# A change to a kernel

A Trainium2 kernel in raw Bass. Each change is traced through the code before it is run; then its result is given, and at the end why.

## The inputs

From the reference program:

~~~python
kernel_name = 'mk_seq_postln_d2_jaxref_r8_6d39f1'
~~~

The reference program's inputs, by name, type and shape:

~~~text
L0_attn_x: float32 [4, 256, 256]
L0_attn_norm1_w: float32 [256]
L0_attn_left_W: float32 [256, 256]
L0_attn_left_b: float32 [256]
L0_attn_right_W: float32 [256, 256]
L0_attn_right_b: float32 [256]
L0_attn_conv_w: float32 [4, 256]
L0_attn_conv_b: float32 [256]
L0_attn_ga_W: float32 [256, 256]
L0_attn_ga_b: float32 [256]
L0_attn_gx_W: float32 [256, 256]
L0_attn_gx_b: float32 [256]
L0_attn_a_param: float32 [256]
L0_attn_out_W: float32 [256, 256]
L0_attn_out_b: float32 [256]
L0_attn_norm2_w: float32 [256]
L0_attn_up1_W: float32 [256, 768]
L0_attn_up1_b: float32 [768]
L0_attn_up2_W: float32 [256, 768]
L0_attn_up2_b: float32 [768]
L0_attn_down_W: float32 [768, 256]
L0_attn_down_b: float32 [256]
L0_ffn_W_up: float32 [1024, 256]
L0_ffn_W_gate: float32 [1024, 256]
L0_ffn_W_down: float32 [256, 1024]
L1_attn_W_Q: float32 [16, 256, 16]
L1_attn_W_K: float32 [16, 256, 16]
L1_attn_W_V: float32 [16, 256, 16]
L1_attn_W_G: float32 [256, 256]
L1_attn_W_O: float32 [256, 256]
L1_attn_gn_weight: float32 [256]
L1_attn_gn_bias: float32 [256]
L1_ffn_factors: float32 [8, 256, 256]
L1_ffn_bias: float32 [256]
~~~

## The kernel

This version passes the check below. Parts that the changes do not touch are left out, as marked.

~~~python
import numpy as np
import concourse.bass as bass
from concourse import mybir
from contextlib import ExitStack
B, S, D = 4, 256, 256
P = 128
NT, NC = S // P, D // P
F, E = 768, 1024
H, DH = 16, 16
CH = 64
SLOT = 2 * DH
QUADS = H // 4
RANK = 8
BANKS = 8
EPS_RMS, EPS_Q, EPS_LN = 1e-8, 1e-8, 1e-5
C_RGLRU = 8.0
VECTORS, _at = {}, 0
for _name, _n in (("norm1_w", 2), ("left_b", 2), ("right_b", 2), ("conv_w", 8), ("conv_b", 2),
                  ("ga_b", 2), ("gx_b", 2), ("a_param", 2), ("norm2_w", 2), ("up1_b", 6),
                  ("up2_b", 6), ("gn_w", 2), ("gn_b", 2)):
    VECTORS[_name] = _at
    _at += _n
N_VECTORS = _at
LOADS, _at = [], 0
for _name, _n in (("rg", 4 * 512), ("out_down", 512 + 6 * 256), ("up_k0", 2 * F), ("up_k1", 2 * F),
                  ("ffn_up", 2 * E), ("ffn_gate", 2 * E), ("ffn_down", 2 * E),
                  ("qkvg", 4 * 512), ("factors0", 2048), ("factors1", 2048), ("o", 512)):
    LOADS.append((_name, _at, _n))
    _at += _n
N_WEIGHTS = _at
# ... lines 31 to 37 stand in the diff
    ("conv", 8), ("conv_split", 8), ("left_right", 6), ("xn_T", 2), ("norm_x0", 1), ("square_x0", 0),
]
# ... lines 40 to 51 stand in the diff
    "mlp": [(k, j) for j in range(F // 256) for k in ("up1", "up2")],
    "down": [("down",)], "x2_T": [("x2_T",)],
    "ffn": [(k, j) for j in range(E // 256) for k in ("fup", "fgate")],
    "ffn_down": [("ffn_down",)], "x3_T": [("x3_T",)],
    "qkv": [("qk", 0), ("qk", 1), ("v",), ("gate",)],
    "qk_T": [("qk_T", 0), ("qk_T", 1), ("kv", 0), ("kv", 1)],
    "scores": [("sc", t, c) for t in range(NT) for c in range(NC)] + [("y", 0), ("y", 1)],
    "y_T": [("y_T",)], "yn_T": [("yn_T",)], "o": [("o",)], "x4_T": [("x4_T",)],
    "f": [("f",)], "quant": [("absum",)],
}
def number_groups():
    order = []
    for (stage, b) in walk({s: s for s in GROUPS}):
        order += [(key[0], b, *key[1:]) for key in GROUPS[stage]]
    return {key: n for n, key in enumerate(order)}
def build(nc, x_dram, vec_dram, row_dram, early_dram, table_dram, w_dram, out_dram):
# ... lines 68 to 71 left out
    with ctx:
        def sb(name, shape, dt=fp32, scope=None):
            return (scope or ctx).enter_context(nc.sbuf_tensor(name, shape, dt))
        def sem(name):
            return ctx.enter_context(nc.semaphore(name))
        x0 = sb("x0", [P, B, NT, D])
        x0o = sb("x0o", [P, B, NT, D])
        x1 = sb("x1", [P, B, NT, D])
        xh = sb("xh", [P, B, NC, S], fp32r)
        xl = sb("xl", [P, B, NC, S], fp32r)
        staging = [sb(f"staging{i}", [P, 2048]) for i in range(2)]
# ... lines 83 to 89 left out
        causal, head_rows = masks[:, 0:CH], masks[:, 3 * CH:3 * CH + 8]
# ... lines 91 to 93 left out
        stats = sb("stats", [P, B, NT, 6])
        mv = sb("mv", [P, B, NT, 2])
        ssq = sb("ssq", [P, B, NT])
        rs = sb("rs", [P, B, NT])
        rse = sb("rse", [P, B, NT])
        neg_half = sb("neg_half", [P, NT * H])
# ... lines 100 to 105 left out
        vmean = sb("vmean", [P, NC, H])
        ysum = sb("ysum", [P, B, NT, H])
        yrs = sb("yrs", [P, B, NT, H])
        square_out = sb("square_out", [P, 2, 256], mybir.dt.bfloat16)
        abs_out = sb("abs_out", [P, 512], mybir.dt.bfloat16)
        yse = sb("yse", [P, NT * H])
# ... lines 112 to 115 left out
        qz = [sb(f"qz{i}", [P, H, P], fp32, r1) for i in range(2)]
        vpad = sb("vpad", [P, 2, NT, H * SLOT], fp32, r1)
        probs = sb("probs", [P, 4, 8 * CH], fp32, r1)
        state_b = sb("state_b", [P, 2, NC, 8 * SLOT], fp32, r1)
        with ExitStack() as r2:
            left = sb("left", [P, B, NC, S], fp32, r2)
            r_gate = sb("r_gate", [P, B, NC, S], fp32, r2)
            i_gate = sb("i_gate", [P, B, NC, S], fp32, r2)
            decay = sb("decay", [P, B, NC, S], fp32, r2)
# ... lines 125 to 138 left out
        qkT = sb("qkT", [P, 4, 4, P], fp32, r2)
# ... lines 140 to 143 left out
        gate = sb("gate", [P, B, NC, S], fp32, r2)
# ... lines 145 to 156 left out
        x_loaded = [sem(f"x_loaded{b}") for b in range(B)]
        vec_loaded, rows_loaded = sem("vec_loaded"), sem("rows_loaded")
        early_loaded, tables_loaded, masks_loaded = sem("early_loaded"), sem("tables_loaded"), sem("masks_loaded")
        raw_loaded = [sem(f"raw_loaded{i}") for i in range(2)]
        filled = sem("filled")
        drained = [sem(f"drained{k}") for k in range(BANKS)]
        half_ready = sem("half_ready")
        pads_ready = sem("pads_ready")
        squares_ready = sem("squares_ready")
        var_ready, rs_ready = sem("var_ready"), sem("rs_ready")
        act_chain = sem("act_chain")
        for_names = ("stats_ready", "quant_step", "vmean_ready", "centred", "softplus_step", "rse_ready",
                     "yse_ready", "pool_hi", "fsum_step")
        (stats_ready, quant_step, vmean_ready, centred, softplus_step, rse_ready, yse_ready, pool_hi,
         fsum_step) = (sem(x) for x in for_names)
        normed = sem("normed")
        hi_ready = sem("hi_ready")
        w_hi, w_lo = sem("w_hi"), sem("w_lo")
        w_ready_p = sem("w_ready_p")
        softplus_a, softplus_d = sem("softplus_a"), sem("softplus_d")
        absums_ready = sem("absums_ready")
        scales_ready, above_ready, ternary_ready = sem("scales_ready"), sem("above_ready"), sem("ternary_ready")
        xo_ready, xs_part, xs_ready, x4b_ready = sem("xo_ready"), sem("xs_part"), sem("xs_ready"), sem("x4b_ready")
        conv_begun, conv_step, conv_ready, conv_hi, conv_lo = (
            sem(x) for x in ("conv_begun", "conv_step", "conv_ready", "conv_hi", "conv_lo"))
        gated_x, decay_ready, tanh_ready, a2_ready, mult2_ready = (
            sem("gated_x"), sem("decay_ready"), sem("tanh_ready"), sem("a2_ready"), sem("mult2_ready"))
        mult_ready, scan_step, lr_ready, lr_hi, lr_lo = (
            sem("mult_ready"), sem("scan_step"), sem("lr_ready"), sem("lr_hi"), sem("lr_lo"))
# ... lines 186 to 191 stand in the diff
        out_stored = [sem(f"out_stored{b}") for b in range(B)]
        def bank(*key):
            return banks[number[key] % BANKS]
        def wait_filled(eng, *key):
            eng.wait_ge(filled, number[key] + 1)
        def wait_drained(eng, *key):
            eng.wait_ge(drained[number[key] % BANKS], number[key] // BANKS + 1)
        def drains(instruction, *key):
            instruction.then_inc(drained[number[key] % BANKS], 1)
        def v(name, c=0, n=1):
            return vec[:, VECTORS[name] + c:VECTORS[name] + c + n]
        def raw_wait(eng, name):
            n = LOAD[name]
            eng.wait_ge(raw_loaded[n % 2], 16 * (n // 2 + 1))
            return staging[n % 2]
        hi_count = {}
        for stage, b in walk({s: s for s in ("xn_T", "x1_T", "x2_T", "x3_T", "x4_T")}):
            hi_count[stage, b] = len(hi_count) + 1
        def hidden_key(n):
            return ("up2", n // 3, n % 3) if n < 3 * B else ("fgate", (n - 3 * B) // 4, (n - 3 * B) % 4)
        weight_count = {}
        for stage, n in walk({s: s for s in ("prep_rg", "prep_out", "prep_up", "prep_down", "prep_qkvg")}):
            weight_count[stage, n] = len(weight_count) + 1
        pool_count = {}
        for stage, n in walk({s: s for s in ("prep_f", "prep_o")}):
# ... lines 217 to 219 left out
        for stage, b in walk({s: s for s in ("square_x0", "out", "down", "ffn_down", "o", "f")}):
            rs_count[stage, b] = len(rs_count) + 1
        ln_count = {}
        for stage, b in walk({s: s for s in ("down", "ffn_down", "o", "f")}):
            ln_count[stage, b] = len(ln_count) + 1
        normed_count = {}
        for stage, b in walk({s: s for s in ("norm_x0", "norm_x1", "norm_x2", "norm_x3", "norm_x4")}):
            normed_count[stage, b] = len(normed_count) + 1
        def slots(ap):
            if len(ap.shape) == 2:
                return ap[:, :].rearrange("p (c h a s) -> p c h a s", c=NC, a=2, s=DH)
            return ap[:, :, :].rearrange("p c (h a s) -> p c h a s", a=2, s=DH)
        own_head = head_rows[:, None, :, None].to_broadcast([P, NC, 8, DH])
        block = ctx.enter_context(nc.Block())
        @block.sync
        def _(sp_eng):
            e = sp_eng
            last_use = [(w_lo, weight_count["prep_rg", 3]),
                        (w_lo, max(weight_count["prep_out", 0], weight_count["prep_down", 0])),
                        (w_lo, weight_count["prep_up", 0]), (w_lo, weight_count["prep_up", 1])]
            last_use += [(ternary_ready, n + 1) for n in range(3)]
            last_use += [(w_lo, weight_count["prep_qkvg", 0]), (fsum_step, 4)]
            e.dma_start(early[:, :], early_dram).then_inc(early_loaded, 16)
# ... lines 243 to 252 stand in the diff
                e.wait_ge(*last_use[n - 2])
                e.dma_start(staging[n % 2][:, 0:cols], w_dram[:, at:at + cols]).then_inc(raw_loaded[n % 2], 16)
                if n == 4:
                    e.dma_start(rope[:, :, :, :], table_dram[:, 0:4 * 2 * D]).then_inc(tables_loaded, 16)
                    e.dma_start(masks[:, :], table_dram[:, 4 * 2 * D:]).then_inc(masks_loaded, 16)
            for b in range(B):
                e.wait_ge(out_ready, b + 1)
                e.dma_start(out_dram[:, b], x0o[:, b]).then_inc(out_stored[b], 16)
            for b in range(B):
                e.wait_ge(out_stored[b], 16)
        @block.tensor
        def _(pe):
            def open_bank(*key):
                n = number[key]
# ... lines 267 to 269 left out
            def split_product(out, stationary, moving, first=True):
# ... lines 271 to 276 left out
                terms += [(sh, mh) for (sh, _), (mh, _) in zip(stationary, moving)]
# ... lines 278 to 300 left out
            def turn(stage, source):
                def work(b):
# ... lines 303 to 309 left out
                return work
# ... lines 311 to 354 left out
            def ffn_down(b):
                if b == 0:
                    pe.wait_ge(ternary_ready, 3)
                pe.wait_ge(hid_lo, 3 * B + 4 * (b + 1))
                tm_product(("ffn_down", b), lambda k: (hh[:, b % 2, k, :], hl[:, b % 2, k, :]), E // P,
                           lambda k: (q_down[:, k, :], None))
            def qkv(b):
                wait_drained(pe, "x3_T", b)
# ... lines 363 to 374 left out
            def qk_T(b):
                for t in range(NT):
                    i = NT * b + t
                    pe.wait_ge(qk_ready, i + 1)
                    dst = open_bank("qk_T", b, t)
                    for c in range(4):
                        last = nc.tensor.transpose(dst[:, c * P:(c + 1) * P], qk[:, i % 4, c * P:(c + 1) * P], ident)
                    last.then_inc(filled, 1)
                wait_drained(pe, "v", b)
                for t in range(NT):
                    dst = open_bank("kv", b, t)
                    for c in range(NC):
                        last = nc.tensor.matmul(dst[:, c * 256:(c + 1) * 256],
                                                qk[:, (NT * b + t) % 4, D + c * P:D + (c + 1) * P],
                                                vpad[:, b % 2, t, c * 256:(c + 1) * 256], start=(c == 0), stop=True,
                                                skip_group_check=True)
                    last.then_inc(filled, 1)
            def scores(b):
# ... lines 393 to 398 stand in the diff
                            part = slice(a * CH, (a + 1) * CH)
                            last = nc.tensor.matmul(dst[part, :], qkT[:, i % 4, 2 + c, part], qz[i % 2][:, 8 * c:8 * c + 8, part],
                                                    start=True, stop=True, skip_group_check=True)
                        last.then_inc(filled, 1)
                for t in range(NT):
                    i = NT * b + t
                    dst = open_bank("y", b, t)
                    pe.wait_ge(state_ready, 2 * b + t + 1)
                    for q in range(QUADS):
                        half = slice((q % 2) * P, (q % 2 + 1) * P)
                        for a, state in ((0, state_a), (1, state_b[:, t])):
                            if t == 0 and a == 0:
                                continue
                            nc.tensor.matmul(dst[:, q * CH:(q + 1) * CH], state[:, q // 2, half],
                                             qkT[:, i % 4, q // 2, a * CH:(a + 1) * CH],
                                             start=(q == 0 and a == 1 - t), stop=False, skip_group_check=True)
                    for q in range(QUADS):
                        wait_drained(pe, "sc", b, t, q // 2)
# ... lines 417 to 423 left out
            def y_T(b):
                dst = open_bank("y_T", b)
                for t in range(NT):
                    wait_drained(pe, "y", b, t)
                    for q in range(QUADS):
                        at = t * D + q * 4 * DH
                        for a in range(2):
                            last = nc.tensor.matmul(dst[a * CH:(a + 1) * CH, at:at + 4 * DH], ys[:, (NT * b + t) % 2, q, :],
# ... lines 432 to 453 left out
            for work, b in walk({
# ... lines 455 to 457 left out
                    "x3_T": turn("x3_T", ("norm_x3", x0)), "qkv": qkv, "qk_T": qk_T, "scores": scores,
                    "y_T": y_T, "yn_T": yn_T, "o": o, "x4_T": turn("x4_T", ("norm_x4", x1)), "f": f}):
                work(b)
        @block.scalar
        def _(act_eng):
            e = act_eng
            A = nc.scalar.activation
            def square_x0(b):
                e.wait_ge(x_loaded[b], 16)
                for t in range(NT):
                    if NT * b + t >= 2:
                        e.wait_ge(squares_ready, NT * b + t - 1)
                    A(square_out[:, t, :], x0[:, b, t, :], ACT.Square, accum_out=ssq[:, b, t:t + 1]).then_inc(squares_ready, 1)
            def turned(stage):
                def work(b):
                    wait_filled(e, stage, b)
                    A(xh[:, b], bank(stage, b)[:, :], ACT.Copy).then_inc(hi_ready, 1)
                return work
            def left_right(b):
                e.wait_ge(vec_loaded, 16)
                wait_filled(e, "left", b)
                for m in range(NC):
                    last = A(left[:, b, m, :], bank("left", b)[:, m * S:(m + 1) * S], ACT.Gelu, bias=v("left_b", m))
# ... lines 481 to 484 left out
                for m in range(NC):
                    last = A(right[:, b % 2, m, 3:], bank("right", b)[:, m * S:(m + 1) * S], ACT.Identity, bias=v("right_b", m))
                drains(last, "right", b)
            def conv_begin(b):
# ... lines 489 to 492 left out
                for m in range(NC):
                    A(conv[:, b % 2, m, :], right[:, b % 2, m, 3:], ACT.Identity, scale=v("conv_w", NC * 3 + m),
                      bias=v("conv_b", m)).then_inc(conv_begun, 1)
            def conv_split(b):
# ... lines 497 to 499 left out
                A(ch[:, b % 2], conv[:, b % 2], ACT.Copy).then_inc(conv_hi, 1)
            def gates(b):
                for name, dst in (("ga", r_gate), ("gx", i_gate)):
                    wait_filled(e, name, b)
                    for m in range(NC):
                        last = A(dst[:, b, m, :], bank(name, b)[:, m * S:(m + 1) * S], ACT.Sigmoid, bias=v(f"{name}_b", m))
                    drains(last, name, b)
            def decays(b):
# ... lines 508 to 510 left out
                for m in range(NC):
                    last = A(decay[:, b, m, :], r_gate[:, b, m, :], ACT.Exp, scale=decay_c[:, 0, m:m + 1])
                last.then_inc(decay_ready, 1)
                e.wait_ge(decay_ready, b + 1)
                for m in range(NC):
                    last = A(r_gate[:, b, m, :], r_gate[:, b, m, :], ACT.Tanh, scale=decay_c[:, 1, m:m + 1])
                last.then_inc(tanh_ready, 1)
            def scan(b):
                e.wait_ge(mult2_ready, b + 1)
                A(r_gate[:, b], r_gate[:, b], ACT.Sqrt).then_inc(mult_ready, 1)
            def out_split(b):
# ... lines 522 to 526 left out
                A(ch[:, b % 2], left[:, b], ACT.Copy).then_inc(lr_hi, 1)
            def square_x1(b):
                wait_drained(e, "out", b)
                for t in range(NT):
                    e.wait_ge(squares_ready, NT * (B + b) + t - 1)
                    A(square_out[:, t, :], x1[:, b, t, :], ACT.Square, accum_out=ssq[:, b, t:t + 1]).then_inc(squares_ready, 1)
            def gated(b, j, name, n, func, biased, count):
# ... lines 534 to 536 left out
                if biased:
                    for m in range(2):
                        last = A(act[:, n % 3, m, :], bank(name, b, j)[:, m * S:(m + 1) * S], func, bias=v("up1_b", 2 * j + m))
                else:
                    last = A(act[:, n % 3], bank(name, b, j)[:, :], func, scale=qc[:, 0:1])
                drains(last, name, b, j)
                wait_drained(e, *hidden_key(n))
                A(hh[:, b % 2, 2 * j:2 * j + 2, :], hid[:, n % 2], ACT.Copy).then_inc(hid_hi, 1)
            def mlp(b):
                if b >= 2:
                    wait_filled(e, "down", b - 2)
                if b == 0:
                    wait_filled(e, "out", B - 1)
                for j in range(F // 256):
                    gated(b, j, "up1", 3 * b + j, ACT.Gelu, True, None)
            def ffn(b):
# ... lines 553 to 558 left out
                for j in range(E // 256):
                    gated(b, j, "fup", 3 * B + 4 * b + j, ACT.Silu, False, None)
            def qkv(b):
                wait_filled(e, "v", b)
                e.wait_ge(vzero, 1)
                if b >= 2:
                    wait_filled(e, "y", b - 2, 1)
                for a in range(2):
                    part = slice(a * CH, (a + 1) * CH)
                    for t in range(NT):
                        last = A(vpad[part, b % 2, t].rearrange("p (h s) -> p h s", s=SLOT)[:, :, a * DH:(a + 1) * DH],
                                 bank("v", b)[part, t * D:(t + 1) * D].rearrange("p (h s) -> p h s", s=DH), ACT.Copy)
                drains(last, "v", b)
                wait_filled(e, "gate", b)
                drains(A(gate[:, b], bank("gate", b)[:, :], ACT.Silu), "gate", b)
            def qk_T(b):
                for t in range(NT):
                    wait_filled(e, "qk_T", b, t)
# ... lines 577 to 582 stand in the diff
                    if b >= 1:
                        wait_filled(e, "y_T", b - 1)
                    drains(A(ys[:, (NT * b + t) % 2], bank("y", b, t)[:, 0:D], ACT.Copy), "y", b, t)
            def y_T(b):
                wait_filled(e, "y_T", b)
                if b >= 1:
                    e.wait_ge(ysum_ready, b)
                A(ysq[:, :, :], bank("y_T", b)[:, :], ACT.Square).then_inc(ysq_ready, 1)
                if b >= 2:
                    wait_filled(e, "yn_T", b - 2)
                drains(A(yn[:, NT * (b % 2):NT * (b % 2 + 1)], bank("y_T", b)[:, :], ACT.Copy), "y_T", b)
            def yn_T(b):
                wait_filled(e, "yn_T", b)
                if b >= 2:
                    e.wait_ge(y3_lo, b - 1)
                for c in range(NC):
                    last = A(y3[:, b % 2, c, :], bank("yn_T", b)[:, c * S:(c + 1) * S], ACT.Identity,
                             scale=v("gn_w", c), bias=v("gn_b", c))
# ... lines 601 to 604 left out
                A(y3h[:, b % 2], y3[:, b % 2], ACT.Copy).then_inc(y3_hi, 1)
            e.wait_ge(vec_loaded, 16)
            A(sp[:, 0, :], v("a_param", 0, 2), ACT.Abs).then_inc(act_chain, 1)
            e.wait_ge(act_chain, 1)
            A(sp[:, 1, :], sp[:, 0, :], ACT.Exp, scale=-1.0).then_inc(act_chain, 1)
            e.wait_ge(act_chain, 2)
            A(sp[:, 2, :], sp[:, 1, :], ACT.Ln, bias=1.0).then_inc(softplus_a, 1)
            def prep_rg(j):
                raw = raw_wait(e, "rg")
                for k in range(NC):
                    src = raw[:, (2 * j + k) * D:(2 * j + k + 1) * D]
                    last = A(w_rg[0][:, j, k, :], src, ACT.Copy, scale=v("norm1_w", k)) if j < 2 else \
                        A(w_rg[0][:, j, k, :], src, ACT.Copy)
                last.then_inc(w_hi, 1)
            def prep_out(_):
                A(w_out[0][:, :, :], raw_wait(e, "out_down")[:, 0:2 * D], ACT.Copy).then_inc(w_hi, 1)
            def prep_down(_):
                A(w_dn[0][:, :, :], raw_wait(e, "out_down")[:, 2 * D:8 * D], ACT.Copy).then_inc(w_hi, 1)
            def prep_up(k):
                A(w_ups[0][:, k, :], raw_wait(e, f"up_k{k}")[:, 0:2 * F], ACT.Copy,
                  scale=v("norm2_w", k)).then_inc(w_hi, 1)
            def prep_qkvg(_):
                raw = raw_wait(e, "qkvg")
                e.wait_ge(centred, NC)
                wait_filled(e, "out", B - 1)
                A(w_qkvg[0][:, :, :], raw[:, :], ACT.Copy).then_inc(w_hi, 1)
            def quant(n):
                raw = raw_wait(e, ("ffn_up", "ffn_gate", "ffn_down")[n])
                for part in range(4 * n, 4 * n + 4):
                    if part >= 1:
                        e.wait_ge(absums_ready, part)
                    at = (part - 4 * n) * 512
                    A(abs_out[:, :], raw[:, at:at + 512], ACT.Abs,
                      accum_out=absums[:, part:part + 1]).then_inc(absums_ready, 1)
            for work, b in walk({
                    "square_x0": square_x0, "xn_T": turned("xn_T"), "left_right": left_right, "conv": conv_begin, "conv_split": conv_split,
                    "gates": gates, "decay": decays, "scan": scan, "lr_split": out_split,
# ... lines 642 to 648 stand in the diff
        def _(dve):
            e, V = dve, nc.vector
            TT, TS, STT = V.tensor_tensor, V.tensor_scalar, V.scalar_tensor_tensor
            def norm(stage, stat_stage, src, dst, mean):
                def work(b):
                    e.wait_ge(rs_ready, rs_count[stat_stage, b])
                    for t in range(NT):
                        if mean:
                            last = TS(dst[:, b, t, :], src[:, b, t, :], mv[:, b, t, 0:1], rs[:, b, t:t + 1],
                                      ALU.subtract, ALU.mult)
                        else:
                            last = TS(dst[:, b, t, :], src[:, b, t, :], rs[:, b, t:t + 1], None, ALU.mult)
                    last.then_inc(out_ready if stage == "final" else normed, 1)
                return work
            def turned(stage):
                def work(b):
                    e.wait_ge(hi_ready, hi_count[stage, b])
                    drains(TT(xl[:, b], bank(stage, b)[:, :].rearrange("p (c s) -> p c s", c=NC),
                              xh[:, b].bitcast(fp32), ALU.subtract), stage, b)
                return work
            def conv_work(b):
# ... lines 670 to 672 left out
                for k in range(3):
                    for m in range(NC):
# ... lines 675 to 679 left out
                        STT(out=dst, in0=right[:, b % 2, m, k:k + S], scalar=v("conv_w", NC * k + m), in1=dst,
                            op0=ALU.mult, op1=ALU.add).then_inc(conv_step if k < 2 else conv_ready, 1)
            def conv_split(b):
                e.wait_ge(conv_hi, b + 1)
                TT(cl[:, b % 2], conv[:, b % 2], ch[:, b % 2].bitcast(fp32), ALU.subtract).then_inc(conv_lo, 1)
            def decays(b):
                e.wait_ge(a2_ready, b + 1)
                e.wait_ge(tanh_ready, b + 1)
                STT(out=r_gate[:, b], in0=squared[:, :], scalar=1.0, in1=r_gate[:, b],
                    op0=ALU.add, op1=ALU.mult).then_inc(mult2_ready, 1)
            def scan(b):
                e.wait_ge(mult_ready, b + 1)
                e.wait_ge(gated_x, b + 1)
                TT(i_gate[:, b], i_gate[:, b], r_gate[:, b], ALU.mult).then_inc(scan_step, 1)
                e.wait_ge(scan_step, 3 * b + 1)
                for m in range(NC):
                    V.tensor_tensor_scan(r_gate[:, b, m, :], decay[:, b, m, :], i_gate[:, b, m, :], 0.0,
                                         ALU.mult, ALU.add).then_inc(scan_step, 1)
                e.wait_ge(scan_step, 3 * b + 3)
                TT(left[:, b], left[:, b], r_gate[:, b], ALU.mult).then_inc(lr_ready, 1)
            def lr_split(b):
                e.wait_ge(lr_hi, b + 1)
                TT(cl[:, b % 2], left[:, b], ch[:, b % 2].bitcast(fp32), ALU.subtract).then_inc(lr_lo, 1)
            def out(b):
                wait_filled(e, "out", b)
                e.wait_ge(xo_ready, b + 1)
                drains(TT(x1[:, b], bank("out", b)[:, :].rearrange("p (t d) -> p t d", t=NT), x0o[:, b], ALU.add),
                       "out", b)
            def hidden_lo(b, j, n):
                e.wait_ge(hid_hi, n + 1)
                TT(hl[:, b % 2, 2 * j:2 * j + 2, :], hid[:, n % 2], hh[:, b % 2, 2 * j:2 * j + 2, :].bitcast(fp32),
                   ALU.subtract).then_inc(hid_lo, 1)
            def mlp(b):
                for j in range(F // 256):
# ... lines 714 to 718 left out
                    for m in range(2):
                        last = STT(out=hid[:, n % 2, m, :], in0=bank("up2", b, j)[:, m * S:(m + 1) * S],
                                   scalar=v("up2_b", 2 * j + m), in1=act[:, n % 3, m, :], op0=ALU.add, op1=ALU.mult)
# ... lines 722 to 725 left out
            def ffn(b):
                for j in range(E // 256):
                    n = 3 * B + 4 * b + j
# ... lines 729 to 731 left out
                    drains(TT(hid[:, n % 2], bank("fgate", b, j)[:, :].rearrange("p (c s) -> p c s", c=2), act[:, n % 3],
                              ALU.mult), "fgate", b, j)
# ... lines 734 to 736 left out
            def close(stage, dst, resid, ready, scaled):
                def work(b):
# ... lines 739 to 742 left out
                    if scaled:
                        last = STT(out=dst[:, b], in0=z, scalar=qc[:, 1:2], in1=resid[:, b], op0=ALU.mult, op1=ALU.add)
                    else:
                        last = TT(dst[:, b], z, resid[:, b], ALU.add)
# ... lines 747 to 755 left out
                return work
            def qkv(b):
                for t in range(NT):
# ... lines 759 to 762 left out
                    if b >= 2 and t == 0:
                        wait_filled(e, "kv", b - 2, 1)
                    if i >= 2:
                        e.wait_ge(qk_ready, i - 1)
                    TT(qk[:, i % 4, :], bank("qk", b, t)[:, :], rope[:, 0, t, :], ALU.mult).then_inc(cos_done, 1)
                    pairs = lambda ap: ap.rearrange("p (n two) -> p n two", two=2)
                    drains(TT(pairs(qk_sin[:, i % 2, :]), pairs(bank("qk", b, t)[:, :])[:, :, ::-1],
                              pairs(rope[:, 1, t, :]), ALU.mult), "qk", b, t)
            def kv(b):
                if b == 0:
                    e.wait_ge(vzero, 1)
                for t in range(NT):
                    wait_filled(e, "kv", b, t)
                    if b >= 1:
                        wait_filled(e, "y", b - 1, 1)
                    kv_t = slots(bank("kv", b, t))
                    last = TT(slots(state_b[:, t])[:, :, :, 1, :], kv_t[:, :, :, 0, :], own_head, ALU.mult)
                    if t == 0:
                        last.then_inc(state_part, 1)
                        last = TT(slots(state_a)[:, :, :, 0, :], kv_t[:, :, :, 1, :], own_head, ALU.mult)
                    drains(last, "kv", b, t)
            def spread(b):
                for t in range(NT):
                    i = NT * b + t
# ... lines 787 to 797 stand in the diff
                        wait_filled(e, "sc", b, t, c)
                        if b > 0:
                            wait_filled(e, "y", b - 1, t)
                        drains(TT(probs[:, 2 * t + c, :].rearrange("p (j s) -> p j s", s=CH),
                                  bank("sc", b, t, c)[:, :].rearrange("p (j s) -> p j s", s=CH),
                                  causal[:, None, :].to_broadcast([P, 8, CH]), ALU.mult), "sc", b, t, c)
            def y_T(b):
                e.wait_ge(ysq_ready, b + 1)
                V.tensor_reduce(ysum[:, b], ysq[:, :, :].rearrange("p t (h s) -> p t h s", s=DH), AX.X,
                                ALU.add).then_inc(ysum_ready, 1)
            def yn_work(b):
                e.wait_ge(yrs_ready, b + 1)
                wait_drained(e, "y_T", b)
                y = yn[:, NT * (b % 2):NT * (b % 2 + 1)].rearrange("p t (h s) -> p (t h) s", s=DH)
                TT(y, y, yrs[:, b].rearrange("p t h -> p (t h)")[:, :, None].to_broadcast([P, NT * H, DH]),
                   ALU.mult).then_inc(yn_ready, 1)
            def yn_T(b):
                wait_drained(e, "yn_T", b)
                wait_drained(e, "gate", b)
                TT(y3[:, b % 2], y3[:, b % 2], gate[:, b], ALU.mult).then_inc(y3_gated, 1)
                e.wait_ge(y3_hi, b + 1)
                TT(y3l[:, b % 2], y3[:, b % 2], y3h[:, b % 2].bitcast(fp32), ALU.subtract).then_inc(y3_lo, 1)
            def prep_rg(j):
                e.wait_ge(w_hi, weight_count["prep_rg", j])
                for k in range(NC):
                    src = staging[LOAD["rg"] % 2][:, (2 * j + k) * D:(2 * j + k + 1) * D]
                    hi = w_rg[0][:, j, k, :].bitcast(fp32)
                    last = STT(out=w_rg[1][:, j, k, :], in0=src, scalar=v("norm1_w", k), in1=hi,
                               op0=ALU.mult, op1=ALU.subtract) if j < 2 else \
                        TT(w_rg[1][:, j, k, :], src, hi, ALU.subtract)
                last.then_inc(w_lo, 1)
            def lo_half(stage, w, load, lo, hi):
                e.wait_ge(w_hi, weight_count[stage, 0])
                TT(w[1][:, :, :], staging[LOAD[load] % 2][:, lo:hi].rearrange("p (k n) -> p k n", k=w[0].shape[1]),
                   w[0][:, :, :].bitcast(fp32), ALU.subtract).then_inc(w_lo, 1)
            def prep_out(_):
                lo_half("prep_out", w_out, "out_down", 0, 2 * D)
            def prep_down(_):
                lo_half("prep_down", w_dn, "out_down", 2 * D, 8 * D)
            def prep_up(k):
                e.wait_ge(w_hi, weight_count["prep_up", k])
                STT(out=w_ups[1][:, k, :], in0=staging[LOAD[f"up_k{k}"] % 2][:, 0:2 * F], scalar=v("norm2_w", k),
                    in1=w_ups[0][:, k, :].bitcast(fp32), op0=ALU.mult, op1=ALU.subtract).then_inc(w_lo, 1)
            def quant(n):
# ... lines 842 to 844 left out
                TS(qs[:, n:n + 1], qs[:, n:n + 1], 1.0 / (D * E), EPS_Q, ALU.mult, ALU.add).then_inc(quant_step, 1)
                e.wait_ge(quant_step, n + 1)
                TS(qt[:, 1, n:n + 1], qs[:, n:n + 1], -0.5, None, ALU.mult)
                TS(qt[:, 0, n:n + 1], qs[:, n:n + 1], 0.5, None, ALU.mult).then_inc(scales_ready, 1)
                if n == 2:
                    TS(qc[:, 0:1], qs[:, 0:1], -1.0, None, ALU.mult)
                    TT(qc[:, 1:2], qs[:, 1:2], qs[:, 2:3], ALU.mult).then_inc(scales_ready, 1)
            def ternary(n):
# ... lines 853 to 856 left out
                STT(out=dst[:, :, :], in0=staging[LOAD[name] % 2][:, :].rearrange("p (k n) -> p k n", k=dst.shape[1]),
                    scalar=qt[:, 1, n:n + 1], in1=dst[:, :, :].bitcast(fp32), op0=ALU.is_lt, op1=ALU.subtract)\
                    .then_inc(ternary_ready, 1)
            def prep_qkvg(_):
# ... lines 861 to 864 left out
                for k in range(NC):
                    part = raw[:, k * 4 * D + 2 * D:k * 4 * D + 3 * D].rearrange("p (h s) -> p h s", s=DH)
                    e.wait_ge(vmean_ready, k + 1)
                    STT(out=part, in0=vmean[:, k, :][:, :, None].to_broadcast([P, H, DH]), scalar=-1.0 / DH, in1=part,
                        op0=ALU.mult, op1=ALU.add).then_inc(centred, 1)
# ... lines 870 to 879 left out
            link(TT(sp[:, 5, :], sp[:, 3, :], sp[:, 4, :], ALU.add))
            link(V.reciprocal(sp[:, 6, :], sp[:, 5, :]))
            link(TT(sp[:, 6, :], sp[:, 6, :], sp[:, 2, :], ALU.mult))
            link(TT(sp[:, 6, :], sp[:, 6, :], sp[:, 4, :], ALU.add))
            link(TT(sp[:, 6, :], sp[:, 6, :], sp[:, 1, :], ALU.mult))
            link(STT(out=sp[:, 7, :], in0=v("a_param", 0, 2), scalar=0.0, in1=sp[:, 6, :], op0=ALU.max, op1=ALU.add))
            link(TS(decay_c[:, 0, :], sp[:, 7, :], -C_RGLRU, None, ALU.mult))
            TS(decay_c[:, 1, :], sp[:, 7, :], C_RGLRU, None, ALU.mult).then_inc(softplus_d, 1)
            for work, b in walk({
                    "norm_x0": norm("norm_x0", "square_x0", x0, x1, False), "xn_T": turned("xn_T"), "conv": conv_work, "conv_split": conv_split,
                    "decay": decays, "scan": scan, "lr_split": lr_split, "out": out,
                    "norm_x1": norm("norm_x1", "out", x1, x0o, False), "x1_T": turned("x1_T"), "mlp": mlp,
                    "down": close("down", x0o, x0, xs_ready, False),
                    "norm_x2": norm("norm_x2", "down", x0o, x0o, True), "x2_T": turned("x2_T"), "ffn": ffn,
                    "ffn_down": close("ffn_down", x0, x0o, None, True),
                    "norm_x3": norm("norm_x3", "ffn_down", x0, x0, True), "x3_T": turned("x3_T"), "qkv": qkv,
                    "qk_T": kv, "qz": spread, "scores": scores, "y_T": y_T, "yn": yn_work, "yn_T": yn_T,
                    "o": close("o", x1, x0, None, False),
                    "norm_x4": norm("norm_x4", "o", x1, x1, True), "x4_T": turned("x4_T"),
# ... lines 899 to 902 left out
                work(b)
        @block.gpsimd
        def _(pool):
            e, G = pool, nc.gpsimd
            def spread_row(n):
                return rows[:, n, :][:, None, :].to_broadcast([P, NT, D])
            def root(stage, src, scale, eps):
                def work(b):
                    if stage == "square_x0":
                        e.wait_ge(squares_ready, NT * (b + 1))
                    elif stage == "out":
                        e.wait_ge(squares_ready, NT * (B + b + 1))
                    else:
                        e.wait_ge(var_ready, ln_count[stage, b])
                    n = rs_count[stage, b]
                    G.tensor_scalar(rse[:, b, :], src(b), scale, eps, ALU.mult, ALU.add).then_inc(rse_ready, 1)
                    e.wait_ge(rse_ready, n)
                    G.tensor_tensor(rs[:, b, :], rse[:, b, :], neg_half[:, 0:NT], ALU.pow).then_inc(rs_ready, 1)
                return work
            def ssq_of(b):
                return ssq[:, b, :]
            def var_of(b):
                return mv[:, b, :, 1]
            def add_out_b(b):
# ... lines 927 to 929 left out
                G.tensor_tensor(x0o[:, b], x0[:, b], spread_row(0), ALU.add).then_inc(xo_ready, 1)
            def gate_x(b):
                wait_drained(e, "gx", b)
                e.wait_ge(conv_ready, NC * (b + 1))
                G.tensor_tensor(i_gate[:, b], i_gate[:, b], conv[:, b % 2], ALU.mult).then_inc(gated_x, 1)
            def square_decay(b):
# ... lines 936 to 938 left out
                G.tensor_tensor(squared[:, :], decay[:, b], decay[:, b], ALU.mult).then_inc(a2_ready, 1)
            def residual(b):
                e.wait_ge(normed, normed_count["norm_x0", b])
                e.wait_ge(xo_ready, b + 1)
                G.tensor_tensor(x0[:, b], x0[:, b], spread_row(1), ALU.add).then_inc(xs_part, 1)
                e.wait_ge(xs_part, b + 1)
                wait_drained(e, "out", b)
                G.tensor_tensor(x0[:, b], x0[:, b], x1[:, b], ALU.add).then_inc(xs_ready, 1)
            def add_ffn_bias(b):
                e.wait_ge(normed, normed_count["norm_x4", b])
                G.tensor_tensor(x0[:, b], x1[:, b], spread_row(2), ALU.add).then_inc(x4b_ready, 1)
            def qkv(b):
                for t in range(NT):
                    i = NT * b + t
                    wait_drained(e, "qk", b, t)
                    G.tensor_tensor(qk[:, i % 4, :], qk[:, i % 4, :], qk_sin[:, i % 2, :], ALU.add).then_inc(qk_ready, 1)
            def clear_values(b):
                if b == 0:
                    wait_filled(e, "down", B - 1)
                    wait_filled(e, "ffn_down", B - 1)
                    G.memset(vpad[:, :, :, :], 0.0)
                    G.memset(state_b[:, :, :, :], 0.0)
                    G.memset(state_a[:, :, :], 0.0).then_inc(vzero, 1)
            def kv(b):
                wait_drained(e, "kv", b, 0)
                e.wait_ge(state_part, b + 1)
                a, b0, b1 = (slots(x)[:, :, :, n, :] for x, n in ((state_a, 0), (state_b[:, 0], 1), (state_b[:, 1], 1)))
                G.tensor_tensor(a, a, b0, ALU.add).then_inc(state_ready, 1)
# ... lines 967 to 972 stand in the diff
                    e.wait_ge(yrs_ready, b)
                G.tensor_scalar(yse[:, :], ysum[:, b], 1.0 / DH, EPS_LN, ALU.mult, ALU.add).then_inc(yse_ready, 1)
                e.wait_ge(yse_ready, b + 1)
                G.tensor_tensor(yrs[:, b], yse[:, :], neg_half[:, :], ALU.pow).then_inc(yrs_ready, 1)
            def split_weights(hi, lo, src):
                G.tensor_scalar(hi, src, 1.0, None, ALU.mult).then_inc(pool_hi, 1)
                pool_his[0] += 1
                e.wait_ge(pool_hi, pool_his[0])
                return G.tensor_tensor(lo, src, hi.bitcast(fp32), ALU.subtract)
            pool_his = [0]
            def ternary(n):
                name = ("ffn_up", "ffn_gate", "ffn_down")[n]
                dst = (q_up, q_gate, q_down)[n]
                raw = raw_wait(e, name)
                e.wait_ge(scales_ready, n + 1)
                G.tensor_scalar(dst[:, :, :], raw[:, :].rearrange("p (k n) -> p k n", k=dst.shape[1]),
                                qt[:, 0, n:n + 1], None, ALU.is_gt).then_inc(above_ready, 1)
            def prep_f(half):
                raw = raw_wait(e, f"factors{half}")
                if half == 0:
                    wait_filled(e, "out", B - 1)
                for r in range(4):
                    n = 4 * half + r
                    if n == 0:
                        G.tensor_scalar(fsum[:, :], raw[:, 0:512], 1.0, None, ALU.mult).then_inc(fsum_step, 1)
                    else:
                        e.wait_ge(fsum_step, n)
                        G.tensor_tensor(fsum[:, :], fsum[:, :], raw[:, r * 512:(r + 1) * 512], ALU.add).then_inc(fsum_step, 1)
                if half == 1:
                    e.wait_ge(fsum_step, RANK)
                    G.tensor_scalar(fsum[:, :], fsum[:, :], float(RANK) ** -0.5, None, ALU.mult).then_inc(fsum_step, 1)
                    e.wait_ge(fsum_step, RANK + 1)
                    split_weights(w_f[0][:, :, :], w_f[1][:, :, :],
                                  fsum[:, :].rearrange("p (k n) -> p k n", k=NC)).then_inc(w_ready_p, 1)
            def prep_o(_):
                raw = raw_wait(e, "o")
                wait_filled(e, "out", B - 1)
                split_weights(w_o[0][:, :, :], w_o[1][:, :, :],
                              raw[:, 0:2 * D].rearrange("p (k n) -> p k n", k=NC)).then_inc(w_ready_p, 1)
            G.memset(neg_half[:, :], -0.5).then_inc(half_ready, 1)
            e.wait_ge(half_ready, 1)
            for work, b in walk({
# ... lines 1015 to 1021 stand in the diff
def tables():
    n = np.arange(S, dtype=np.float64)[:, None]
    half = DH // 2
    xscale = (np.arange(0, DH, 2, dtype=np.float64) + 0.4 * DH) / (1.4 * DH)
    scale = xscale[None, :] ** (n / 64.0)
    angle = n * (1.0 / 10000.0 ** (np.arange(half, dtype=np.float64) / half))[None, :]
    gamma = 1.0 - np.exp(np.linspace(np.log(1.0 / 32), np.log(1.0 / 64), H))
    sign = np.tile([-1.0, 1.0], half)
    table = np.zeros((2, S, 2, H, DH))
    for part, (s, g) in enumerate(((scale, gamma[None, :] ** n), (1.0 / scale, gamma[None, :] ** -n))):
        for which, wave in enumerate((np.cos(angle), np.sin(angle))):
            row = np.repeat(wave * s, 2, axis=1) * (sign if which else 1.0)
            table[which, :, part] = g[:, :, None] * row[:, None, :]
    rope = table.reshape(2, NT, P, 2 * D).transpose(2, 0, 1, 3).reshape(P, -1)
# ... lines 1036 to 1039 left out
    head_rows = p[:, None] // DH == np.arange(8)[None, :]
    early = np.concatenate([np.eye(P), np.ones((P, P))], axis=1)
    return early.astype(np.float32), np.concatenate([rope, causal, *pick, head_rows], axis=1).astype(np.float32)
def kernel(**inputs):
# ... lines 1044 to 1066 left out
    arrays = {
        "x": a["L0_attn_x"].reshape(B, NT, P, D).transpose(2, 0, 1, 3),
# ... lines 1069 to 1074 left out
    out = nc.dram_tensor("out", (P, B, NT, D), mybir.dt.float32, kind="ExternalOutput").ap()
    build(nc, *args, out)
    got = run(nc, [arrays], core_ids=[0]).results[0]["out"]
    return np.ascontiguousarray(got.transpose(1, 2, 0, 3).reshape(B, S, D))
~~~

## The check

Each version is built for the chip and then run in the instruction-level simulator with its race detector on. The run must end, and the outputs must be finite and agree with the reference within bounds. A version can fail by a data race, a semaphore race, a deadlock, NaN or inf, wrong values, a read of memory that it has not written, or a refusal by the build. The simulator fills memory that was never written with NaN and refuses most reads of bytes that still belong to an earlier tile.

## Change 1, to the kernel above

~~~diff
--- before.py
+++ after.py
@@ -31,7 +31,7 @@
 LOAD = {name: n for n, (name, _, _) in enumerate(LOADS)}
 STAGES = [
     ("final", 44), ("f", 43), ("x4_T", 42), ("norm_x4", 41), ("o", 40), ("yn_T", 39), ("yn", 38),
-    ("y_T", 37), ("scores", 36), ("qz", 35), ("qk_T", 35), ("qkv", 34),
+    ("y_T", 37), ("scores", 36), ("qk_T", 35), ("qz", 35), ("qkv", 34),
     ("x3_T", 32), ("norm_x3", 31), ("ffn_down", 30), ("ffn", 29),
     ("x2_T", 27), ("norm_x2", 26), ("down", 25), ("mlp", 24),
     ("x1_T", 22), ("norm_x1", 21), ("out", 20), ("lr_split", 19), ("scan", 18), ("decay", 14), ("gates", 10),
@@ -40,12 +40,14 @@
 STAGES += [("clear", 34), ("add_out_b", 15), ("residual", 22), ("prep_rg", 0), ("prep_out", 6), ("prep_down", 6), ("prep_up", 8), ("quant", 16), ("ternary", 17), ("prep_qkvg", 26),
            ("prep_f", 28), ("prep_o", 30)]
 COUNT = {"prep_up": 2, "prep_rg": 4, "prep_out": 1, "prep_down": 1, "quant": 3, "ternary": 3, "prep_qkvg": 1, "prep_f": 2, "prep_o": 1}
+STRIDE = {}
 STEPS = max(s for _, s in STAGES) + B
 def walk(work):
     for step in range(STEPS):
         for stage, start in STAGES:
-            if stage in work and 0 <= step - start < COUNT.get(stage, B):
-                yield work[stage], step - start
+            n, rest = divmod(step - start, STRIDE.get(stage, 1))
+            if stage in work and rest == 0 and 0 <= n < COUNT.get(stage, B):
+                yield work[stage], n
 GROUPS = {
     "xn_T": [("xn_T",)], "left_right": [("left",), ("right",)], "gates": [("ga",), ("gx",)],
     "out": [("out",)], "x1_T": [("x1_T",)],
@@ -186,6 +188,7 @@
         hid_hi, hid_lo = sem("hid_hi"), sem("hid_lo")
         cos_done, sin_done, qk_ready = sem("cos_done"), sem("sin_done"), sem("qk_ready")
         state_part, state_ready, vzero, qz_ready, probs_ready = sem("state_part"), sem("state_ready"), sem("vzero"), sem("qz_ready"), sem("probs_ready")
+        qz_ready_a, qz_ready_p = sem("qz_ready_a"), sem("qz_ready_p")
         ysq_ready, ysum_ready, yrs_ready, yn_ready = sem("ysq_ready"), sem("ysum_ready"), sem("yrs_ready"), sem("yn_ready")
         y3_ready, y3_gated, y3_hi, y3_lo = sem("y3_ready"), sem("y3_gated"), sem("y3_hi"), sem("y3_lo")
         out_ready = sem("out_ready")
@@ -243,10 +246,10 @@
             e.dma_start(vec[:, :], vec_dram).then_inc(vec_loaded, 16)
             for b in range(B):
                 e.dma_start(x0[:, b], x_dram[:, b]).then_inc(x_loaded[b], 16)
-                if b == 0:
-                    for n in range(2):
-                        _, at, cols = LOADS[n]
-                        e.dma_start(staging[n][:, 0:cols], w_dram[:, at:at + cols]).then_inc(raw_loaded[n], 16)
+                if b in (0, B - 1):
+                    n = min(b, 1)
+                    _, at, cols = LOADS[n]
+                    e.dma_start(staging[n][:, 0:cols], w_dram[:, at:at + cols]).then_inc(raw_loaded[n], 16)
             e.dma_start(rows[:, :, :], row_dram).then_inc(rows_loaded, 16)
             for n in range(2, len(LOADS)):
                 _, at, cols = LOADS[n]
@@ -393,6 +396,8 @@
                 for t in range(NT):
                     i = NT * b + t
                     pe.wait_ge(qz_ready, i + 1)
+                    pe.wait_ge(qz_ready_a, i + 1)
+                    pe.wait_ge(qz_ready_p, i + 1)
                     for c in range(NC):
                         dst = open_bank("sc", b, t, c)
                         for a in range(2):
@@ -577,6 +582,17 @@
                     if b >= 2:
                         wait_filled(e, "y", b - 2, t)
                     drains(A(qkT[:, (NT * b + t) % 4], bank("qk_T", b, t)[:, :], ACT.Copy), "qk_T", b, t)
+            def spread(b):
+                if b == 0:
+                    e.wait_ge(masks_loaded, 16)
+                for t in range(NT):
+                    i = NT * b + t
+                    wait_drained(e, "qk_T", b, t)
+                    if b >= 1:
+                        wait_filled(e, "sc", b - 1, t, NC - 1)
+                    for h in range(8, 12):
+                        last = A(qz[i % 2][:, h, :], qkT[:, i % 4, 1, :], ACT.Copy, scale=head_rows[:, h - 8:h - 7])
+                    last.then_inc(qz_ready_a, 1)
             def scores(b):
                 for t in range(NT):
                     wait_filled(e, "y", b, t)
@@ -642,7 +658,7 @@
                     "out": square_x1, "quant": quant, "prep_rg": prep_rg, "prep_out": prep_out, "prep_down": prep_down,
                     "prep_up": prep_up, "prep_qkvg": prep_qkvg,
                     "x1_T": turned("x1_T"), "mlp": mlp, "x2_T": turned("x2_T"), "ffn": ffn,
-                    "x3_T": turned("x3_T"), "qkv": qkv, "qk_T": qk_T, "scores": scores, "y_T": y_T,
+                    "x3_T": turned("x3_T"), "qkv": qkv, "qk_T": qk_T, "qz": spread, "scores": scores, "y_T": y_T,
                     "yn_T": yn_T, "x4_T": turned("x4_T")}):
                 work(b)
         @block.vector
@@ -787,11 +803,8 @@
                     wait_drained(e, "qk_T", b, t)
                     if b >= 1:
                         wait_filled(e, "sc", b - 1, t, NC - 1)
-                    for c in range(NC):
-                        last = TT(qz[i % 2][:, 8 * c:8 * c + 8, :],
-                                  qkT[:, i % 4, c, :][:, None, :].to_broadcast([P, 8, P]),
-                                  head_rows[:, :, None].to_broadcast([P, 8, P]), ALU.mult)
-                    last.then_inc(qz_ready, 1)
+                    TT(qz[i % 2][:, 0:8, :], qkT[:, i % 4, 0, :][:, None, :].to_broadcast([P, 8, P]),
+                       head_rows[:, :, None].to_broadcast([P, 8, P]), ALU.mult).then_inc(qz_ready, 1)
             def scores(b):
                 for t in range(NT):
                     for c in range(NC):
@@ -967,6 +980,18 @@
                 wait_drained(e, "kv", b, 1)
                 e.wait_ge(state_ready, 2 * b + 1)
                 G.tensor_tensor(b1, b1, a, ALU.add).then_inc(state_ready, 1)
+            def spread(b):
+                if b == 0:
+                    e.wait_ge(masks_loaded, 16)
+                for t in range(NT):
+                    i = NT * b + t
+                    wait_drained(e, "qk_T", b, t)
+                    if b >= 1:
+                        wait_filled(e, "sc", b - 1, t, NC - 1)
+                    for h in range(12, H):
+                        last = G.tensor_scalar(qz[i % 2][:, h, :], qkT[:, i % 4, 1, :], head_rows[:, h - 8:h - 7], None,
+                                               ALU.mult)
+                    last.then_inc(qz_ready_p, 1)
             def y_T(b):
                 e.wait_ge(ysum_ready, b + 1)
                 if b >= 1:
@@ -1015,7 +1040,7 @@
                     "square_x0": root("square_x0", ssq_of, 1.0 / D, EPS_RMS), "add_out_b": add_out_b, "gates": gate_x,
                     "decay": square_decay, "out": root("out", ssq_of, 1.0 / D, EPS_RMS), "residual": residual,
                     "down": root("down", var_of, 1.0, EPS_LN), "ffn_down": root("ffn_down", var_of, 1.0, EPS_LN),
-                    "clear": clear_values, "qkv": qkv, "qk_T": kv, "y_T": y_T, "o": root("o", var_of, 1.0, EPS_LN),
+                    "clear": clear_values, "qkv": qkv, "qk_T": kv, "qz": spread, "y_T": y_T, "o": root("o", var_of, 1.0, EPS_LN),
                     "norm_x4": add_ffn_bias, "f": root("f", var_of, 1.0, EPS_LN),
                     "ternary": ternary, "prep_f": prep_f, "prep_o": prep_o}):
                 work(b)
~~~

### Trace

1. The hunks in order.
- `STAGES`: `qk_T` now precedes `qz` at step 35.
- `STRIDE = {}` and a `divmod` test in `walk`.
- New semaphores `qz_ready_a` and `qz_ready_p`.
- Sync queue: the `staging[1]` load moves behind the load of `x0[:, 3]`.
- PE `scores`: two more waits per t.
- ACT: `spread` writes heads 8..11 of `qz`, reading `qkT` and `head_rows`, and is registered as "qz".
- DVE: `spread` keeps heads 0..7 only.
- Pool: `spread` writes heads 12..15 and is registered as "qz".

2. `walk`. With the stride 1, `divmod(step - start, 1)` gives n = step - start and rest 0. For step 34 and start 35 it gives (-1, 0), and `0 <= n` rejects it. The yields match the old ones. `number_groups` walks only names in `GROUPS`, and "qz" is not among them. Bank numbers and all the count dictionaries therefore keep their values.

3. Loads. At b = 0, `n = min(0, 1)` is 0; at b = 3, n is 1. Both staging loads are issued once, each raising its own `raw_loaded[n]` by 16. The loop from n = 2 still issues later. For n = 3 it waits on `last_use[1]`, a `w_lo` count that needs the out_down load already consumed. Nothing earlier on this queue waits for staging 1. This closes.

4. Do the three writers cover what PE reads? PE multiplies `qz[i % 2][:, 8 * c:8 * c + 8, part]` for c = 0, 1. DVE writes 0:8 from `qkT[..., 0, :]` with all 8 columns of `head_rows`. ACT writes h = 8..11 from chunk 1, columns 0..3. Pool writes h = 12..15 from chunk 1, columns 4..7. The old code used chunk c and column h - 8c, so the values agree. Multiplying by 0 or 1 in fp32 is exact.

5. Operand legality. ACT `Copy` with a `[P, 1]` scale pointer has the form of `prep_rg`'s `ACT.Copy, scale=v("norm1_w", k)`; the Trainium skill's ScalarE page lists scale as an immediate or a per-partition pointer. Shapes are [128,128] to [128,128] in fp32. Pool's `tensor_scalar` with a pointer and `None` has the form used in `ternary`. `qz`, `qkT` and `masks` come from `sb`, so Pool touches no PSUM. Two further semaphores sit well inside 256 by the declarations visible.

6. Semaphore counts. DVE, ACT and Pool each raise their own semaphore once per (b, t). PE waits for `i + 1` on all three: 1 and 2 at b = 0, 5 at b = 2, t = 0, and 8 at the end. Each has one incrementing engine, so no other increment can satisfy a wait. ACT and Pool increment on the last of four instructions. ACT is a strict FIFO. On Pool each core works in order, and the last instruction completes only when all eight cores have finished it, so each core's earlier shares are finished too. `clear_values` already marks three memsets by the last.

7. Read after write on `qkT`. ACT writes it with `drains(A(qkT[...]...), "qk_T", b, t)`. ACT's spread waits `wait_drained(e, "qk_T", b, t)`, which covers the same-engine hazard; Pool has the same wait. Does reordering matter for ACT? With "qz" first, ACT would wait for a drain it had yet to issue. The `STAGES` change puts ACT `qk_T(b)` ahead of its `spread(b)`, which removes that cycle.

8. Write after read. `qz[i % 2]` is slot t because NT = 2. Both new writers wait for `("sc", b - 1, t, NC - 1)`. For b = 1, t = 0 this is the second score group of (0, 0), after both PE reads of that slot; `filled` rises in PE order. `qkT[i % 4]` recurs after two b. ACT `qk_T(2)` waits `wait_filled(e, "y", 0, t)`. PE fills that y only after all three `qz` waits for (0, t), so ACT's and Pool's reads of the old `qkT` are over.

9. The reused region. `qz` is in scope `r1`, whose other occupants are partly left out. Could ACT or Pool now overwrite something DVE was using? `qk_T(0)` transposes wait for `qk_ready`, and Pool's `qkv(0)` add follows DVE's qk drain for b = 0. DVE reaches `qkv(0)` at step 34, after all its work through step 33, including the last ffn and ffn_down. Pool's own earlier work precedes that add. PE's `ffn_down(3)` precedes its transposes. All three new writes come after the `qk_T` drain, so these orders reach ACT and Pool too.

10. `head_rows`. ACT and Pool each wait `masks_loaded` to 16 at b = 0. DVE `kv(0)` now runs before `spread(0)` and reads `own_head`. Did the old order give it a wait inside `spread`? The whole of DVE `spread` is visible through its printed head and the hunk, and no masks wait was there, nor is any in `kv`. The printed parts of ACT and PE `qk_T` hold none either. A masks wait of DVE, if it has one, is therefore in an omitted line that runs before stage 35. Moving `kv` ahead of `spread` does not step over a visible wait.

11. Deadlock, middle trip, step 36 (b = 1).
- PE runs `scores(0)`, `qk_T(1)`, `qkv(2)`.
- DVE runs `scores(0)`, `kv(1)`, `spread(1)`, `qkv(2)`.
- ACT runs `scores(0)`, `qk_T(1)`, `spread(1)`, `qkv(2)`.
- Pool runs `kv(1)`, `spread(1)`, `qkv(2)`.

PE `scores(0)` needs the three spreads of step 35, which all stand earlier. DVE `kv(1)` waits for y(0, 1), in `scores(0)`. Pool `kv(1)` waits for DVE's kv drains; Pool `spread(1)` waits for ACT's drain and sc(0). Every edge points to an earlier place.

12. First trip, step 35: PE `kv(0)` waits for the v drain from ACT `qkv(0)`, which waits `vzero`. Pool raises it in `clear` at step 34, after its `qkv(0)`. Last trip, b = 3: sc(2) and y(2) are filled at step 38 before `qk_T(3)`, and `scores(3)` at step 39 finds counts 7 and 8. Banks: kv(b, 1) reuses the bank of sc(b - 1, 0, 1), which DVE drained in `scores(b - 1)`, ahead of `kv(b)` in its queue. No cycle appears.

13. Weighing. No fault is found. The riskiest new access is Pool's and ACT's write of `qz` beside DVE's, closed for reuse by `wait_filled(e, "sc", b - 1, t, NC - 1)` and for reading by PE's two added waits. The remaining doubt is how DVE is ordered after the masks load, and the contents of `r1`. The forecast is a pass.

Verdict before the run: it passes the check (chance of passing: 90 in 100).

### Result

The version passed the check.

## Why change 1 passed

A near version deadlocked:

~~~text
DeadlockException: Deadlock detected!
simulate(): machine quiescent with 33 timeline(s) still parked — deadlock:
  core 0 I-1469: parked on SemWait { wait: SyncWait { sync_type: semaphore, id: 114, ant_name: Some("drained2"), wait_mode: sem_ge_imm, wait_value: Some(14), wait_reg: None }, receive_overhead_ns: 29 }
  core 0 I-2564: parked on SemWait { wait: SyncWait { sync_type: semaphore, id: 114, ant_name: Some("drained2"), wait_mode: sem_ge_imm, wait_value: Some(14), wait_reg: None }, receive_overhead_ns: 8 }
[cut]
~~~

From that version to this one:

~~~diff
--- before.py
+++ after.py
@@ -32,5 +32,5 @@
 STAGES = [
     ("final", 44), ("f", 43), ("x4_T", 42), ("norm_x4", 41), ("o", 40), ("yn_T", 39), ("yn", 38),
-    ("y_T", 37), ("scores", 36), ("qz", 35), ("qk_T", 35), ("qkv", 34),
+    ("y_T", 37), ("scores", 36), ("qk_T", 35), ("qz", 35), ("qkv", 34),
     ("x3_T", 32), ("norm_x3", 31), ("ffn_down", 30), ("ffn", 29),
     ("x2_T", 27), ("norm_x2", 26), ("down", 25), ("mlp", 24),
~~~

The easiest place to break is the scalar queue. The new scalar `spread` runs `wait_drained(e, "qk_T", b, t)`, and the only increment that meets it is issued by the same queue: `drains(A(qkT[:, (NT * b + t) % 4], bank("qk_T", b, t)[:, :], ACT.Copy), "qk_T", b, t)`. Both stages start at step 35, so `walk` orders them by their place in `STAGES`. The line `("qk_T", 35), ("qz", 35)` puts the drain first.

The near version has `("qz", 35), ("qk_T", 35)`, so the scalar queue waits for an increment that stands behind the wait. Its message fits exactly. Before `qk_T(0)` come 96 groups of four complete b from `xn_T` to `ffn_down`, 3 `absum`, 3 `x3_T` and 4 of `qkv(0)`: 106. Then 106 % 8 = 2 and 106 // 8 + 1 = 14, the printed `drained2` and `wait_value: Some(14)`. The message names no engine: the two printed instructions can be waits of the `spread` functions, or one can be the tensor queue's wait to open the next group in that bank, whose lines are left out.

The rule is from the code: a queue that waits on its own later increment never moves. Reuse is guarded separately, by `wait_filled(e, "sc", b - 1, t, NC - 1)` and by the tensor queue's waits on all three `qz` semaphores.

The trace in hindsight. The forecast was right. Step 7 decided it: the scalar engine would wait for a drain "it had yet to issue", which is the near version's deadlock. Steps 8, 11 and 12 recount correctly, including `kv(b, 1)` reusing the bank of `sc(b - 1, 0, 1)`, eight groups earlier. Step 10 left open how the vector engine is ordered after the masks load, and step 9 rested on the partly unprinted contents of `r1`. The passing run settles both doubts for the simulator with its race detector; a run on a chip is not run.

To carry over. When work is moved onto a queue that also issues the increment it waits for, check the emission order of the two stages on that queue, here their order in `STAGES` at the same step.
